# A change to a kernel

A Trainium2 kernel in Tile for eight cores. Each change is traced through the code before it is run; then its result is given, and at the end why.

## The inputs

From the reference program:

~~~python
kernel_name = 'mk_conv_seq_d2_conv_nchw512_r2_19dfc5'
~~~

The reference program's inputs, by name, type and shape, before any split over the cores:

~~~text
x: bfloat16 [16, 256, 32, 32]
L0_conv_gn_w: bfloat16 [256]
L0_conv_gn_b: bfloat16 [256]
L0_conv_qkv_w: bfloat16 [768, 256]
L0_conv_qkv_b: bfloat16 [768]
L0_conv_proj_w: bfloat16 [256, 256]
L0_conv_proj_b: bfloat16 [256]
L1_conv_router_w: bfloat16 [8, 256]
L1_conv_router_b: bfloat16 [8]
L1_conv_w1: bfloat16 [8, 64, 256, 1, 1]
L1_conv_w2: bfloat16 [8, 64, 64, 3, 3]
L1_conv_w3: bfloat16 [8, 256, 64, 1, 1]
L1_conv_g1: bfloat16 [64]
L1_conv_b1: bfloat16 [64]
L1_conv_m1: bfloat16 [64]
L1_conv_v1: bfloat16 [64]
L1_conv_g2: bfloat16 [64]
L1_conv_b2: bfloat16 [64]
L1_conv_m2: bfloat16 [64]
L1_conv_v2: bfloat16 [64]
L1_conv_g3: bfloat16 [256]
L1_conv_b3: bfloat16 [256]
L1_conv_m3: bfloat16 [256]
L1_conv_v3: bfloat16 [256]
~~~

## The kernel

This version passes the check below.

~~~python
import numpy as np
from concourse import mybir, bass
from concourse.libnrt import (PhysicalAddress, get_dma_mask_from_physical,
                              logical_to_physical_core_id)
DT = mybir.dt.bfloat16
F32 = mybir.dt.float32
ALU = mybir.AluOpType
ACT = mybir.ActivationFunctionType
ET = mybir.EngineType
def input_shard_spec():
    return {"x": (("core_a", "core_b", "hbm"), None, None, None)}
def phys_of(logical, node):
    return PhysicalAddress.from_phys(
        logical_to_physical_core_id(logical, node, trn_type="TRN2"), node_id=node)
class Kern:
    def __init__(self, tc, ins, outs):
        self.tc, self.nc, self.ins, self.out = tc, tc.nc, ins, outs[0]
    def evac(self, eng, out, in_, bias=None, relu=False, accum=None):
        nc = self.nc
        if eng == "a":
            func = ACT.Relu if relu else (ACT.Identity if bias is not None else ACT.Copy)
            kw = {}
            if bias is not None:
                kw["bias"] = bias
            if accum is not None:
                kw["accum_out"] = accum
            nc.scalar.activation(out, in_, func, **kw)
        else:
            if bias is None:
                nc.vector.tensor_copy(out, in_)
            elif relu:
                nc.vector.tensor_scalar(out, in_, bias, 0.0, ALU.add, ALU.max)
            elif accum is not None:
                nc.vector.tensor_scalar(out, in_, bias, None, ALU.add, ALU.add, accum_out=accum)
            else:
                nc.vector.tensor_scalar(out, in_, bias, None, ALU.add)
    def setup(self):
        nc, ins, cp = self.nc, self.ins, self.const
        x = ins["x"]
        self.x = [cp.tile([128, 2, 1024], DT, name=f"x{i}") for i in range(2)]
        for t in range(2):
            nc.sync.dma_start(out=self.x[0][:, t], in_=x[0, t * 128:(t + 1) * 128].rearrange("p h w -> p (h w)"))
        eye = nc.inline_tensor(np.eye(128, dtype=np.float32), name="c_eye")
        d64 = (np.arange(128)[:, None] % 64 == np.arange(128)[None, :] % 64).astype(np.float32)
        bd = (np.arange(128)[:, None] // 8 == np.arange(128)[None, :] // 8).astype(np.float32) / 8.0
        d64t = nc.inline_tensor(d64, name="c_d64")
        bdt = nc.inline_tensor(bd, name="c_bd")
        self.ident = cp.tile([128, 128], DT, name="ident")
        self.d64 = cp.tile([128, 128], DT, name="d64")
        self.bd = cp.tile([128, 128], F32, name="bd")
        nc.gpsimd.dma_start(self.ident[:], eye[:])
        nc.gpsimd.dma_start(self.d64[:], d64t[:])
        va = cp.tile([16, 128], DT, name="va")
        vb = cp.tile([64, 128], DT, name="vb")
        qw = cp.tile([128, 6, 256], DT, name="qw")
        nc.scalar.dma_start(out=qw[:], in_=ins["L0_conv_qkv_w"].rearrange("(k p) c -> p k c", p=128))
        nc.scalar.dma_start(out=va[0:2], in_=ins["L0_conv_gn_w"].rearrange("(k c) -> k c", c=128))
        nc.scalar.dma_start(out=va[2:4], in_=ins["L0_conv_gn_b"].rearrange("(k c) -> k c", c=128))
        nc.scalar.dma_start(out=va[4:10], in_=ins["L0_conv_qkv_b"].rearrange("(k c) -> k c", c=128))
        nc.scalar.dma_start(out=va[10:12], in_=ins["L0_conv_proj_b"].rearrange("(k c) -> k c", c=128))
        nc.sync.dma_start(out=self.bd[:], in_=bdt[:])
        nc.sync.dma_start(out=self.x[1][:], in_=x[1].rearrange("(t p) h w -> p t (h w)", p=128))
        pw = cp.tile([128, 2, 256], DT, name="pw")
        nc.sync.dma_start(out=pw[:], in_=ins["L0_conv_proj_w"].rearrange("(k p) c -> p k c", p=128))
        r = 0
        for n in ("g3", "b3", "m3", "v3"):
            nc.sync.dma_start(out=vb[r:r + 2], in_=ins["L1_conv_" + n].rearrange("(k c) -> k c", c=128))
            r += 2
        for n in ("g1", "b1", "m1", "v1", "g2", "b2", "m2", "v2"):
            for h in range(2):
                nc.sync.dma_start(out=vb[r:r + 1, h * 64:(h + 1) * 64], in_=ins["L1_conv_" + n].rearrange("(k c) -> k c", k=1))
            r += 1
        for t in range(2):
            nc.sync.dma_start(out=vb[r:r + 8], in_=ins["L1_conv_router_w"][:, t * 128:(t + 1) * 128])
            r += 8
        nvb = r
        self.rb = cp.tile([1, 8], DT, name="rb")
        nc.sync.dma_start(out=self.rb[:], in_=ins["L1_conv_router_b"].rearrange("(k c) -> k c", k=1))
        w1r = cp.tile([128, 4, 256], DT, name="w1r")
        w2r = cp.tile([128, 4, 576], DT, name="w2r")
        w3r = cp.tile([128, 8, 2, 64], DT, name="w3r")
        nc.sync.dma_start(out=w1r[:], in_=ins["L1_conv_w1"].rearrange("(k e) o i a b -> (e o) k (i a b)", e=2))
        nc.sync.dma_start(out=w2r[:], in_=ins["L1_conv_w2"].rearrange("(k e) o i a b -> (e o) k (i a b)", e=2))
        for t in range(2):
            nc.sync.dma_start(out=w3r[:, :, t], in_=ins["L1_conv_w3"][:, t * 128:(t + 1) * 128].rearrange("e p i a b -> p e (i a b)"))
        self.onesf = cp.tile([128, 128], F32, name="onesf")
        nc.gpsimd.memset(self.onesf[:], 1.0)
        self.onesb = cp.tile([1, 128], DT, name="onesb")
        nc.gpsimd.memset(self.onesb[:], 1.0)
        self.mhalf = cp.tile([128, 8], F32, name="mhalf")
        nc.gpsimd.memset(self.mhalf[:], -0.5)
        wT_ps = [self.psS.tile([128, 1024], DT, name="S", tag="S") for _ in range(2)]
        self.wT = [cp.tile([128, 768], DT, name=f"wT{t}") for t in range(2)]
        for t in range(2):
            for k in (0, 2, 1, 3, 4, 5):
                nc.tensor.transpose(wT_ps[t][:, k * 128:(k + 1) * 128], qw[:, k, t * 128:(t + 1) * 128], self.ident[:])
            self.evac("a", self.wT[t][:], wT_ps[t][:, 0:768])
        va_ps = self.psM.tile([128, 16], DT, name="M", tag="M")
        nc.tensor.transpose(va_ps[:, 0:12], va[0:12], self.ident[0:12, 0:12])
        self.vA = cp.tile([128, 12], F32, name="vA")
        self.evac("v", self.vA[:], va_ps[:, 0:12])
        self.late = (pw, vb, nvb, w1r, w2r, w3r)
    def setup_late(self):
        nc, cp = self.nc, self.const
        pw, vb, nvb, w1r, w2r, w3r = self.late
        pps = self.psM.tile([128, 2, 256], DT, name="M", tag="M")
        self.pT = cp.tile([128, 2, 256], DT, name="pT")
        for t in range(2):
            for k in range(2):
                nc.tensor.transpose(pps[:, t, k * 128:(k + 1) * 128], pw[:, k, t * 128:(t + 1) * 128], self.ident[:])
        self.evac("v", self.pT[:], pps[:])
        yield
        vps = self.psM.tile([128, 64], DT, name="M", tag="M")
        nc.tensor.transpose(vps[:, 0:nvb], vb[0:nvb], self.ident[0:nvb, 0:nvb])
        vB = cp.tile([128, 64], F32, name="vB")
        self.evac("v", vB[:, 0:nvb], vps[:, 0:nvb])
        yield
        self.rwT = cp.tile([128, 16], F32, name="rwT")
        nc.gpsimd.tensor_scalar(self.rwT[:], vB[:, 16:32], 1.0 / 1024.0, 0.0, ALU.mult, ALU.add)
        gv = cp.tile([128, 4, 4], F32, name="gv")
        for i in range(4):
            nc.gpsimd.tensor_copy(gv[:, i, 0:2], vB[:, 2 * i:2 * i + 2])
            nc.gpsimd.tensor_copy(gv[:, i, 2:3], vB[:, 8 + i:9 + i])
            nc.gpsimd.tensor_copy(gv[:, i, 3:4], vB[:, 12 + i:13 + i])
        sc = cp.tile([128, 4], F32, name="bnsc")
        self.bnt = cp.tile([128, 4], F32, name="bnt")
        nc.gpsimd.tensor_scalar(sc[:], gv[:, 3], 1.0, 1e-5, ALU.mult, ALU.add)
        nc.gpsimd.tensor_tensor(sc[:], sc[:], self.mhalf[:, 0:4], ALU.pow)
        nc.gpsimd.tensor_mul(sc[:], sc[:], gv[:, 0])
        nc.gpsimd.tensor_mul(self.bnt[:], sc[:], gv[:, 2])
        nc.gpsimd.tensor_sub(self.bnt[:], gv[:, 1], self.bnt[:])
        yield
        self.w1 = cp.tile([128, 4, 256], DT, name="w1")
        self.w2 = cp.tile([128, 4, 9, 64], DT, name="w2")
        nc.vector.tensor_scalar(self.w1[:], w1r[:], sc[:, 2:3], None, ALU.mult)
        yield
        for k in range(4):
            nc.vector.tensor_scalar(self.w2[:, k], w2r[:, k].rearrange("p (i t) -> p t i", t=9), sc[:, 3:4], None, ALU.mult)
            yield
        w3s = cp.tile([128, 2, 8, 64], DT, name="w3s")
        for t in range(2):
            nc.vector.tensor_scalar(w3s[:, t], w3r[:, :, t], sc[:, t:t + 1], None, ALU.mult)
        yield
        self.w3T = cp.tile([128, 4, 256], DT, name="w3T")
        for k in range(4):
            ps = self.psM.tile([128, 2, 128], DT, name="M", tag="M")
            for t in range(2):
                nc.tensor.transpose(ps[:, t], w3s[:, t, 2 * k:2 * k + 2], self.ident[:])
            self.evac("v", self.w3T[:, k].rearrange("p (t o) -> p t o", t=2), ps[:])
            yield
        self.h1 = [cp.tile([128, 34 * 34 + 8], DT, name=f"h1_{i}") for i in range(2)]
        for i in range(2):
            nc.gpsimd.memset(self.h1[i][:], 0.0)
        yield
    def gn(self, img):
        nc, wp = self.nc, self.work
        x = self.x[img]
        st = wp.tile([128, 2, 2, 6], F32, name="gnst")
        mv = wp.tile([128, 2, 2], F32, name="gnmv")
        for t in range(2):
            for c in range(2):
                nc.vector.bn_stats(st[:, t, c], x[:, t, c * 512:(c + 1) * 512])
            yield
        for t in range(2):
            nc.vector.bn_aggr(mv[:, t], st[:, t])
        m2 = wp.tile([128, 2], F32, name="gnm2")
        nc.vector.tensor_mul(m2[:], mv[:, :, 0], mv[:, :, 0])
        nc.vector.tensor_add(mv[:, :, 1], mv[:, :, 1], m2[:])
        gps = self.psM.tile([128, 2, 2], F32, name="M", tag="M")
        nc.tensor.matmul(gps[:], self.bd[:], mv[:], start=True, stop=True)
        yield
        g = wp.tile([128, 2, 2], F32, name="gng")
        nc.vector.tensor_copy(g[:], gps[:])
        var = wp.tile([128, 2], F32, name="gnvar")
        nc.vector.tensor_mul(var[:], g[:, :, 0], g[:, :, 0])
        nc.vector.tensor_sub(var[:], g[:, :, 1], var[:])
        nc.vector.tensor_scalar(var[:], var[:], 0.0, 1e-5, ALU.max, ALU.add)
        nc.gpsimd.tensor_tensor(var[:], var[:], self.mhalf[:, 0:2], ALU.pow)
        scl = wp.tile([128, 2], F32, name="gnscl")
        sh = wp.tile([128, 2], F32, name="gnsh")
        nc.vector.tensor_mul(scl[:], var[:], self.vA[:, 0:2])
        nc.vector.tensor_mul(sh[:], g[:, :, 0], scl[:])
        nc.vector.tensor_sub(sh[:], self.vA[:, 2:4], sh[:])
        self.xn[img] = xn = wp.tile([128, 2, 1024], DT, name="xn", bufs=2)
        for t in range(2):
            nc.vector.tensor_scalar(xn[:, t], x[:, t], scl[:, t:t + 1], sh[:, t:t + 1], ALU.mult, ALU.add)
            yield
    def qkv(self, img, first):
        nc, wp = self.nc, self.work
        xn = self.xn[img]
        self.q[img] = q = wp.tile([128, 2, 1024], DT, name="q", bufs=2)
        self.k[img] = k = wp.tile([128, 2, 1024], DT, name="k", bufs=2)
        self.v[img] = v = wp.tile([128, 8, 4, 65], DT, name="v", bufs=2)
        nc.gpsimd.memset(v[:, :, :, 64:65], 1.0)
        n = 0
        def proj(dst, oc, mh):
            nonlocal n
            ps = self.psM.tile([128, 512], F32, name="M", tag="M")
            for t in range(2):
                nc.tensor.matmul(ps[:], self.wT[t][:, oc * 128:(oc + 1) * 128], xn[:, t, mh * 512:(mh + 1) * 512],
                                 start=(t == 0), stop=(t == 1))
            self.evac("a" if first and n % 2 else "v", dst[:, oc % 2, mh * 512:(mh + 1) * 512], ps[:],
                      bias=self.vA[:, 4 + oc:5 + oc])
            n += 1
        def vproj(j):
            ps = self.psM.tile([128, 2, 256], F32, name="M", tag="M")
            for i in range(2):
                for t in range(2):
                    nc.tensor.matmul(ps[:, i], xn[:, t, (j + i) * 128:(j + i + 1) * 128], self.wT[t][:, 512:768],
                                     start=(t == 0), stop=(t == 1))
            self.evac("v", v[:, j:j + 2, :, 0:64], ps[:].rearrange("p j (h d) -> p j h d", h=4))
        proj(q, 0, 0)
        proj(k, 2, 0)
        yield
        proj(k, 2, 1)
        yield
        for j in (0, 2, 4, 6):
            vproj(j)
            yield
        proj(q, 1, 0)
        proj(k, 3, 0)
        yield
        proj(k, 3, 1)
        yield
        proj(q, 0, 1)
        yield
        proj(q, 1, 1)
        yield
    def attn_S(self, img, hp, mh, j):
        nc = self.nc
        S = self.psS.tile([128, 2, 512], F32, name="S", tag="S")
        q, k = self.q[img], self.k[img]
        for h in range(2):
            r = slice(h * 64, h * 64 + 64)
            nc.tensor.matmul(S[:, h], k[r, hp, j * 128:(j + 1) * 128], q[r, hp, mh * 512:(mh + 1) * 512],
                             start=True, stop=True)
        P = self.pP.tile([128, 2, 512], DT, name="P")
        nc.scalar.activation(P[:], S[:], ACT.Exp, scale=0.125)
        return P
    def attn_AV(self, img, hp, mh, j, P):
        nc = self.nc
        if j == 0:
            self.av = self.psA.tile([128, 2, 512], F32, name="A", tag="A")
        v = self.v[img]
        for h in range(2):
            for mt in range(4):
                nc.tensor.matmul(self.av[:, h, mt * 65:mt * 65 + 65], P[:, h, mt * 128:(mt + 1) * 128],
                                 v[:, j, hp * 2 + h], start=(j == 0 and mt == 0), stop=(j == 7 and mt == 3))
    def attn_fin(self, img, hp, mh):
        nc, wp = self.nc, self.work
        av = self.av[:, :, 0:260].rearrange("p h (m d) -> p h m d", d=65)
        den = wp.tile([128, 2, 4, 1], F32, name="den", bufs=2)
        nc.vector.reciprocal(den[:], av[:, :, :, 64:65])
        on = wp.tile([128, 4, 2, 64], DT, name="on", bufs=2)
        for h in range(2):
            nc.vector.tensor_tensor(on[:, :, h], av[:, h, :, 0:64], den[:, h].to_broadcast([128, 4, 64]), ALU.mult)
        tp = self.psM.tile([128, 512], DT, name="M", tag="M")
        for mt in range(4):
            nc.tensor.transpose(tp[:, mt * 128:(mt + 1) * 128], on[:, mt], self.ident[:])
        self.evac("v", self.oT[img][:, hp, mh * 512:(mh + 1) * 512], tp[:], bias=self.vA[:, 8 + hp:9 + hp])
    def proj(self, img, mh, tail):
        nc, wp = self.nc, self.work
        oT, x, x1 = self.oT[img], self.x[img], self.x1[img]
        for oc in range(2):
            ps = self.psM.tile([128, 512], F32, name="M", tag="M")
            cols = slice(mh * 512, mh * 512 + 512)
            for t in range(2):
                nc.tensor.matmul(ps[:], self.pT[:, t, oc * 128:(oc + 1) * 128], oT[:, t, cols], start=(t == 0), stop=False)
            nc.tensor.matmul(ps[:], self.ident[:], x[:, oc, cols], start=False, stop=True)
            self.evac("a" if tail and oc else "v", x1[:, oc, cols], ps[:], bias=self.vA[:, 10 + oc:11 + oc],
                      accum=self.pool_[img][:, oc, mh:mh + 1])
            yield
    def conv(self, img, tail):
        nc, wp = self.nc, self.work
        x1, h1 = self.x1[img], self.h1[img]
        pr = wp.tile([128, 4, 8], F32, name="pr")
        for oc in range(2):
            nc.vector.tensor_tensor(pr[:, 2 * oc:2 * oc + 2], self.rwT[:, oc * 8:oc * 8 + 8].unsqueeze(1).to_broadcast([128, 2, 8]),
                                    self.pool_[img][:, oc].unsqueeze(2).to_broadcast([128, 2, 8]), ALU.mult)
        lg = self.psM.tile([128, 8], F32, name="M", tag="M")
        nc.tensor.matmul(lg[:], self.onesb[:], self.rb[:], start=True, stop=False)
        for i in range(4):
            nc.tensor.matmul(lg[:], self.onesf[:], pr[:, i], start=False, stop=(i == 3))
        th = wp.tile([128, 8], F32, name="th")
        nc.scalar.activation(th[:], lg[:], ACT.Tanh, scale=0.5)
        rs = wp.tile([128, 4], F32, name="rs")
        thv = th[:].rearrange("p (k e) -> p e k", e=2)
        for h in range(2):
            r = slice(h * 64, h * 64 + 64)
            nc.vector.tensor_scalar(rs[r], thv[r, h], 0.5, 0.5, ALU.mult, ALU.add)
        R = wp.tile([128, 4, 128], DT, name="R")
        nc.vector.tensor_tensor(R[:], self.d64[:].unsqueeze(1).to_broadcast([128, 4, 128]),
                                rs[:].unsqueeze(2).to_broadcast([128, 4, 128]), ALU.mult)
        yield
        W1 = wp.tile([128, 2, 128], DT, name="W1")
        ps = self.psM.tile([128, 2, 128], F32, name="M", tag="M")
        for t in range(2):
            for k in range(4):
                nc.tensor.matmul(ps[:, t], self.w1[:, k, t * 128:(t + 1) * 128], R[:, k], start=(k == 0), stop=(k == 3))
        self.evac("v", W1[:], ps[:])
        yield
        W2 = wp.tile([128, 6, 64], DT, name="W2")
        w2v = self.w2
        ps = self.psM.tile([128, 6, 64], F32, name="M", tag="M")
        for kh in range(3):
            for k in range(4):
                nc.tensor.matmul(ps[:, kh], w2v[:, k, 3 * kh:3 * kh + 2], R[:, k, 0:64], start=(k == 0), stop=(k == 3))
            yield
        for kh in range(3):
            for k in range(4):
                nc.tensor.matmul(ps[0:64, 3 + kh], w2v[:, k, 3 * kh + 2], R[:, k, 0:64], start=(k == 0), stop=(k == 3))
            yield
        self.evac("v", W2[:, 0:3], ps[:, 0:3])
        self.evac("v", W2[0:64, 3:6], ps[0:64, 3:6])
        W3 = wp.tile([128, 256], DT, name="W3")
        ps = self.psM.tile([128, 256], F32, name="M", tag="M")
        for k in range(4):
            nc.tensor.matmul(ps[:], R[:, k], self.w3T[:, k], start=(k == 0), stop=(k == 3))
        self.evac("v", W3[:], ps[:])
        yield
        h1v = h1[:, 0:34 * 34].rearrange("p (r c) -> p r c", c=34)
        h1s = h1[:, 0:34 * 34 + 1]
        for mh in range(2):
            ps = self.psM.tile([128, 512], F32, name="M", tag="M")
            for t in range(2):
                nc.tensor.matmul(ps[:], W1[:, t], x1[:, t, mh * 512:(mh + 1) * 512], start=(t == 0), stop=(t == 1))
            psv = ps[:].rearrange("p (r c) -> p r c", c=32)
            r0 = 1 + mh * 16
            self.evac("v", h1v[0:64, r0:r0 + 16, 1:33], psv[0:64], bias=self.bnt[0:64, 2:3], relu=True)
            self.evac("a" if tail else "v", h1v[64:128, r0:r0 + 16, 0:32], psv[64:128], bias=self.bnt[64:128, 2:3], relu=True)
            yield
        ps = self.psM.tile([128, 512], F32, name="M", tag="M")
        for i in range(6):
            kh = i % 3
            for c in range(2):
                r0 = kh + 16 * c
                if i < 3:
                    lhsT, rhs = W2[:, kh], h1v[:, r0:r0 + 16, 0:32]
                else:
                    lhsT, rhs = W2[0:64, 3 + kh], h1v[0:64, r0:r0 + 16, 2:34]
                nc.tensor.matmul(ps[c * 64:c * 64 + 64], lhsT, rhs, start=(i == 0), stop=(i == 5))
            yield
        h2 = wp.tile([128, 512], DT, name="h2")
        self.evac("v", h2[:], ps[:], bias=self.bnt[:, 3:4], relu=True)
        yield
        y = self.y[img]
        for oc in range(2):
            pss = [self.psM.tile([128, 512], F32, name="M", tag="M") for _ in range(2)]
            for c in range(2):
                nc.tensor.matmul(pss[c][:], self.ident[:], x1[:, oc, c * 512:(c + 1) * 512], start=True, stop=False)
            for c in range(2):
                r = slice(c * 64, c * 64 + 64)
                nc.tensor.matmul(pss[c][:], W3[r, oc * 128:(oc + 1) * 128], h2[r], start=False, stop=True)
            for c in range(2):
                self.evac("a" if tail and c else "v", y[:, oc, c * 512:(c + 1) * 512], pss[c][:],
                          bias=self.bnt[:, oc:oc + 1], relu=True)
            yield
    def send(self, cc, img):
        nc, tc, out = self.nc, self.tc, self.out
        y, ev = self.y[img], self.every[img]
        for arm in tc.SwitchCoreId([ET.Pool, ET.SP]):
            me = arm.logical % 8
            base = arm.logical - me
            pa0 = phys_of(base, arm.node_id_4)
            if me:
                mask = get_dma_mask_from_physical(arm.pa.phys, pa0.phys)
                for oc in range(2):
                    cc.remote_dma(ev[oc][:, me - 1], y[:, oc], remote_sem=cc.sems[img * 2 + oc], pid=pa0.pnc,
                                  routing_id=pa0.rid, dma_engine_mask=mask)
            else:
                n = sum(bin(get_dma_mask_from_physical(phys_of(base + s, arm.node_id_4).phys, pa0.phys)).count("1")
                        for s in range(1, 8))
                for oc in range(2):
                    ch = slice(oc * 128, oc * 128 + 128)
                    nc.sync.dma_start(out=out[img, ch].rearrange("p h w -> p (h w)"), in_=y[:, oc])
                    cc.wait_inc(cc.sems[img * 2 + oc], n, acquire=[ev[oc][:]])
                    nc.sync.dma_start(out=out[2 + img::2, ch].rearrange("s p h w -> p s (h w)"), in_=ev[oc][:])
    def run(self):
        tc, nc = self.tc, self.nc
        self.xn, self.q, self.k, self.v = {}, {}, {}, {}
        with (tc.sbuf_pool(name="const", bufs=1) as self.const,
              tc.sbuf_pool(name="work", bufs=1) as self.work,
              tc.sbuf_pool(name="pp", bufs=6) as self.pP,
              tc.psum_pool(name="psS", bufs=2) as self.psS,
              tc.psum_pool(name="psA", bufs=1) as self.psA,
              tc.psum_pool(name="psM", bufs=2) as self.psM):
            cp = self.const
            self.oT = [cp.tile([128, 2, 1024], DT, name=f"oT{i}") for i in range(2)]
            self.x1 = [cp.tile([128, 2, 1024], DT, name=f"x1_{i}") for i in range(2)]
            self.y = [cp.tile([128, 2, 1024], DT, name=f"y{i}") for i in range(2)]
            self.pool_ = [cp.tile([128, 2, 2], F32, name=f"pool{i}") for i in range(2)]
            self.every = [[cp.tile([128, 7, 1024], DT, name=f"ev{i}{o}") for o in range(2)] for i in range(2)]
            evs = [e[:] for pair in self.every for e in pair]
            self.setup()
            for _ in self.gn(0):
                pass
            qk = self.qkv(0, True)
            for _ in range(2):
                next(qk)
            def chain(*gens):
                for g in gens:
                    yield from g
            with tc.collective(replica_groups=[list(range(8))], shared_outs=evs, sems=5) as cc:
                passed = cc.remote_sem_update_broadcast(cc.sems[4]).ins
                fill = chain(qk, self.setup_late(), self.gn(1), self._lazy(lambda: self.qkv(1, False)))
                steps = [(i, hp, mh, j) for i in range(2) for mh in range(2) for hp in range(2) for j in range(8)]
                pend = []
                post = []
                def do_av():
                    (i, hp, mh, j), P = pend.pop(0)
                    self.attn_AV(i, hp, mh, j, P)
                    if j == 7:
                        self.attn_fin(i, hp, mh)
                        if hp == 1:
                            post.append(self.proj(i, mh, i == 1 and mh == 1))
                            if mh == 1:
                                post.append(self.conv(i, i == 1))
                                post.append(self._lazy(lambda: self._send(cc, i)))
                for n, s in enumerate(steps):
                    pend.append((s, self.attn_S(*s)))
                    if n == 0:
                        for _ in range(4):
                            next(qk)
                    if len(pend) > 2:
                        do_av()
                    if n < 32:
                        self._adv(fill, 1)
                        if n == 31:
                            self._adv(fill, 1000)
                    if post:
                        if not self._adv(post[0], 1):
                            post.pop(0)
                while pend:
                    do_av()
                while post:
                    self._adv(post.pop(0), 1000)
                cc.wait_inc(cc.sems[4], passed.remote_sem_inc(), acquire=evs)
    def _lazy(self, f):
        yield from f()
    def _send(self, cc, i):
        self.send(cc, i)
        yield
    @staticmethod
    def _adv(g, n):
        for _ in range(n):
            try:
                next(g)
            except StopIteration:
                return False
        return True
def kernel(tc, ins, outs):
    Kern(tc, ins, outs).run()
~~~

## The check

Each version is built for the chip and then run in the instruction-level simulator with its race detector on. The run must end, and the outputs must be finite and agree with the reference within bounds. A version can fail by a data race, a semaphore race, a deadlock, NaN or inf, wrong values, a read of memory that it has not written, or a refusal by the build. The simulator fills memory that was never written with NaN and refuses most reads of bytes that still belong to an earlier tile. Tile gives a tile its slot at its first write; tiles of one tag take their slots in the order in which the code first writes them, while other ready work may be reordered; a deadlock over slots is found when the kernel is built. The race detector takes semaphore waits and drains, with what follows from them, as order. Queue order serves between TensorE's matmuls and transposes, except in the row-tile case below; on another engine it does not order a compute instruction's write after an earlier compute instruction's read, whatever the distance. It also counts as data races, when nothing orders them, two engines on one PSUM bank and 32-partition quadrant, reads included; two matmuls from different row tiles of one tiling mode into one bank and quadrant; and two Pool instructions in which different Q7 cores both read or both write the same 16 partitions, the cores being counted from each operand's start partition. A wait on an engine's compute instruction covers its earlier compute instructions. Most reads of SBUF or PSUM bytes last written under another tensor's name are refused, padding included.

## Change 1, to the kernel above

~~~diff
--- before.py
+++ after.py
@@ -246,18 +246,80 @@
             for mt in range(4):
                 nc.tensor.matmul(self.av[:, h, mt * 65:mt * 65 + 65], P[:, h, mt * 128:(mt + 1) * 128],
                                  v[:, j, hp * 2 + h], start=(j == 0 and mt == 0), stop=(j == 7 and mt == 3))
-    def attn_fin(self, img, hp, mh):
-        nc, wp = self.nc, self.work
+    def attn_norm(self, img, hp, mh, mts=4, av=None, rec=None):
+        nc, wp = self.nc, self.work
+        if rec is None:
+            rec = self.rec[img][:, mh * 2 + hp]
         av = self.av[:, :, 0:260].rearrange("p h (m d) -> p h m d", d=65)
-        den = wp.tile([128, 2, 4, 1], F32, name="den", bufs=2)
-        nc.vector.reciprocal(den[:], av[:, :, :, 64:65])
+        nc.vector.reciprocal(rec, av[:, :, :, 64:65])
         on = wp.tile([128, 4, 2, 64], DT, name="on", bufs=2)
         for h in range(2):
-            nc.vector.tensor_tensor(on[:, :, h], av[:, h, :, 0:64], den[:, h].to_broadcast([128, 4, 64]), ALU.mult)
+            nc.vector.tensor_tensor(on[:, :, h], av[:, h, :, 0:64], rec[:, h].to_broadcast([128, 4, 64]), ALU.mult)
+        return on
+    def attn_tr(self, img, hp, mh, on):
+        nc = self.nc
         tp = self.psM.tile([128, 512], DT, name="M", tag="M")
         for mt in range(4):
             nc.tensor.transpose(tp[:, mt * 128:(mt + 1) * 128], on[:, mt], self.ident[:])
         self.evac("v", self.oT[img][:, hp, mh * 512:(mh + 1) * 512], tp[:], bias=self.vA[:, 8 + hp:9 + hp])
+    def attn_fin(self, img, hp, mh):
+        self.attn_tr(img, hp, mh, self.attn_norm(img, hp, mh))
+    def flag(self, img):
+        nc, wp = self.nc, self.work
+        rec = self.rec[img][:].rearrange("p u h m o -> p (u h m o)")
+        low = wp.tile([128, 32], F32, name="glow")
+        cnt = wp.tile([128, 1], F32, name="gcnt")
+        good = wp.tile([128, 32], F32, name="ggood")
+        nc.vector.tensor_scalar(low[:], rec, 1e25, None, ALU.is_le)
+        nc.vector.scalar_tensor_tensor(good[:], rec, 1e-25, low[:], ALU.is_ge, ALU.mult, accum_out=cnt[:])
+        ps = self.psM.tile([1, 1], F32, name="M", tag="M")
+        nc.tensor.matmul(ps[:], cnt[:], self.onesf[:, 0:1], start=True, stop=True)
+        n = wp.tile([1, 1], mybir.dt.int32, name="gn_ok", bufs=2)
+        nc.vector.tensor_copy(n[:], ps[:])
+        return n
+    def guard_rows(self, img, hp, mh, h, mt, on):
+        nc, wp = self.nc, self.work
+        q, k, v = self.q[img], self.k[img], self.v[img]
+        r = slice(h * 64, h * 64 + 64)
+        m = slice(mh * 512 + mt * 128, mh * 512 + mt * 128 + 128)
+        mx = wp.tile([128, 3], F32, name="gmx")
+        S = [self.psM.tile([128, 512], F32, name="M", tag="M") for _ in range(2)]
+        for c in range(2):
+            nc.tensor.matmul(S[c][:], q[r, hp, m], k[r, hp, c * 512:(c + 1) * 512], start=True, stop=True)
+            nc.vector.tensor_reduce(mx[:, c:c + 1], S[c][:], mybir.AxisListType.X, ALU.max)
+        nc.vector.tensor_tensor(mx[:, 2:3], mx[:, 0:1], mx[:, 1:2], ALU.max)
+        nc.vector.tensor_scalar(mx[:, 2:3], mx[:, 2:3], -0.125, None, ALU.mult)
+        P = wp.tile([128, 8, 128], DT, name="gP")
+        for c in range(2):
+            nc.scalar.activation(P[:, 4 * c:4 * c + 4], S[c][:].rearrange("p (j n) -> p j n", j=4), ACT.Exp,
+                                 scale=0.125, bias=mx[:, 2:3])
+        tp = self.psM.tile([128, 8, 128], DT, name="M", tag="M")
+        for j in range(8):
+            nc.tensor.transpose(tp[:, j], P[:, j], self.ident[:])
+        PT = wp.tile([128, 8, 128], DT, name="gPT")
+        nc.vector.tensor_copy(PT[:], tp[:])
+        av = self.psM.tile([128, 65], F32, name="M", tag="M")
+        for j in range(8):
+            nc.tensor.matmul(av[:], PT[:, j], v[:, j, hp * 2 + h], start=(j == 0), stop=(j == 7))
+        rec = wp.tile([128, 1], F32, name="grec")
+        nc.vector.reciprocal(rec[:], av[:, 64:65])
+        nc.vector.tensor_scalar(on[:, mt, h], av[:, 0:64], rec[:], None, ALU.mult)
+    def guard(self, img):
+        nc, tc, wp = self.nc, self.tc, self.work
+        n = self.flags[img]
+        rv = nc.values_load(n[0:1, 0:1], min_val=0, max_val=4096)
+        with tc.If(rv < 4096):
+            for mh in range(2):
+                for hp in range(2):
+                    on = wp.tile([128, 4, 2, 64], DT, name="on", bufs=2)
+                    for h in range(2):
+                        for mt in range(4):
+                            self.guard_rows(img, hp, mh, h, mt, on)
+                    self.attn_tr(img, hp, mh, on)
+                for _ in self.proj(img, mh, False):
+                    pass
+            for _ in self.conv(img, False):
+                pass
     def proj(self, img, mh, tail):
         nc, wp = self.nc, self.work
         oT, x, x1 = self.oT[img], self.x[img], self.x1[img]
@@ -357,6 +419,7 @@
             yield
     def send(self, cc, img):
         nc, tc, out = self.nc, self.tc, self.out
+        self.guard(img)
         y, ev = self.y[img], self.every[img]
         for arm in tc.SwitchCoreId([ET.Pool, ET.SP]):
             me = arm.logical % 8
@@ -390,6 +453,8 @@
             self.y = [cp.tile([128, 2, 1024], DT, name=f"y{i}") for i in range(2)]
             self.pool_ = [cp.tile([128, 2, 2], F32, name=f"pool{i}") for i in range(2)]
             self.every = [[cp.tile([128, 7, 1024], DT, name=f"ev{i}{o}") for o in range(2)] for i in range(2)]
+            self.rec = [cp.tile([128, 4, 2, 4, 1], F32, name=f"rec{i}") for i in range(2)]
+            self.flags = {}
             evs = [e[:] for pair in self.every for e in pair]
             self.setup()
             for _ in self.gn(0):
@@ -412,6 +477,8 @@
                     if j == 7:
                         self.attn_fin(i, hp, mh)
                         if hp == 1:
+                            if mh == 1:
+                                self.flags[i] = self.flag(i)
                             post.append(self.proj(i, mh, i == 1 and mh == 1))
                             if mh == 1:
                                 post.append(self.conv(i, i == 1))
~~~

### Trace

1. Hunks in order.
 - `attn_fin` is split into `attn_norm` (the reciprocal now goes into `self.rec[img][:, mh * 2 + hp]`; tag "den" disappears) and `attn_tr` (one "M" bank, writes `oT`).
 - `flag` is new: `glow`, `gcnt`, `ggood`, one "M" tile [1,1], int32 `gn_ok` with bufs=2.
 - `guard_rows` is new: `gmx`, `gP`, `gPT`, `grec`, four "M" tiles per call, and it writes `on[:, mt, h]`.
 - `guard` is new: `values_load`, then `tc.If(rv < 4096)` around attention, `proj` and `conv`, which rewrite `oT`, `x1`, `pool_`, `h1`, `y`.
 - `send` calls `self.guard(img)` first.
 - `run` adds `rec0/1` [128,4,2,4,1] F32 and `flags`.
 - `do_av` calls `flag(i)` at j=7, hp=1, mh=1.

2. `attn_norm` shapes. `av[:, :, :, 64:65]` is [128,2,4,1]. `self.rec[img][:, u]` is also [128,2,4,1], with u = 0..3. `rec[:, h]` is [128,4,1], broadcast to [128,4,64] just as `den[:, h]` was. The parameters `mts` and `av` are unused; the local `av` is overwritten from `self.av`. `on` is returned and transposed at once by `attn_fin`, so the order is the old one. Nothing changes for the normal path.

3. Is all of `rec` written before `flag` reads it? The step order is i, mh, hp, j, so for one image u runs 0, 1, 2, 3. `flag(i)` is called directly after `attn_fin(i, 1, 1)`, the writer of u=3. Each u fills 8 floats, 4×8 = 32, and `rearrange("p u h m o -> p (u h m o)")` covers exactly these 32 contiguous floats under the same tensor name. No unwritten byte is read.

4. The count in `flag`. `low` is 1.0 where rec ≤ 1e25. `good` is (rec ≥ 1e-25) × low, with `accum_out=cnt[:]`. Summed along the row this is 32; the matmul `cnt` [128,1] against `onesf[:, 0:1]` gives 128×32 = 4096. fp32 holds 4096 exactly and the copy into int32 keeps it. `min_val=0, max_val=4096` holds. On ordinary inputs a denominator is a sum of 1024 exponentials of moderate arguments, so its reciprocal lies well inside the band and the branch is not entered.
 Would an accumulator that does not add break this? A product per row would give 128, and the branch would be taken. The Trainium skill does not say how this op's accumulator combines elements, so the branch body has to be correct as well. It is traced below.

5. Operands in `flag`. `rec`, `low`, `good` are SBUF F32 starting at partition 0, so the two-input VectorE op has both inputs in one quadrant and the quadrant hang condition is not met. The matmul is fp32 by fp32, M=1, N=1, into one bank; VectorE reads PSUM and writes SBUF. All are legal.

6. "M" slots, bufs=2, when `flag` runs. Step 31 is popped at n=33. `fill` was drained at n=31. `proj(0,0)`, queued at n=17, finished around n=20. So no generator holds an "M" tile across a yield at `flag(0)`. For `flag(1)`, in `while pend`, `post[0]` may be `proj(1,0)`, which evacuates each `ps` before its yield. If `conv(0)` were still between its W2 yields it would hold one slot, and `flag`'s tile would use the other, written and read immediately. No slot cycle appears.

7. When `guard(0)` is traced. `conv(0)` has about 20 yields and starts near n=36, so `send(0)` falls near n=57, with image 1's attention in flight. "S", "P" and `self.av` tiles are live there, but the body uses none of them: `guard_rows` takes only "M" and work tags. Each "M" tile written earlier in the code has all its readers earlier too, so the If never needs a release that comes after it.

8. `guard_rows`, first trip (mh=0, hp=0, h=0, mt=0). `S[0]` and `S[1]` take both slots, [128,512] F32 = 2 KiB each. `q[r, hp, m]` is [64,128] and `k[r, hp, c*512...]` is [64,512], both starting at the same partition. VectorE reduces each; `gmx` columns 0, 1, then 2 are written before being read.
 Does ScalarE's Exp meet VectorE's reduce in the same bank? Exp takes `bias=mx[:, 2:3]`, which follows both reduces, so the reads are ordered by data, apart from Tile's own same-bank serialization.
 `tp` is [128,8,128] in bf16, 2 KiB, one bank; its first write comes after both Exps are in the code, so S[0]'s slot can be released. `av` is the fourth tile and needs S[1]'s slot, also finished. The next call's S tiles wait on the `gPT` copy and on the last read of `av`. No deadlock.

9. Row tiles inside the branch: h changes from 0 to 1 after mt=3. The h=0 S matmuls and the h=1 S matmuls use different row tiles and may land in the same bank. Between them lie reads by VectorE and ScalarE and a `tp` or `av` occupant, so a completion wait stands between the two matmuls. Queue order is not what this rests on. Middle trip (hp=1, h=1, mt=2): r = 64..127, m = 256..383 for mh=0; the same argument holds.

10. Values in the branch. P has query rows m on partitions, with j as the key block; the transpose gives keys on partitions and 128 queries; matmul with `v[:, j, hp*2+h]` (65 columns) gives row sums in column 64. `on[:, mt, h]` is [128,64], and all eight (h, mt) pairs are written before `attn_tr` reads `on`. Subtracting the row maximum makes Exp at most about 1. This is the same softmax.
 Is `q[0]` still alive? q, k, v have bufs=2 and two images, so no third tile takes the slot.

11. The rerun of `proj` and `conv`. Both `mh` are reprojected before `conv`, so both columns of `pool_` are refreshed. `x` is unchanged; `h1` borders stay zero because only the interior is rewritten. Generators are exhausted by `for _ in`. The rewrite of `y` precedes `remote_dma` and `dma_start` in the code, and Tile tracks these accesses.

12. Space. Old tiles: const about 122 KiB (57,344 bytes of `ev`), q/k/v/xn about 32 KiB, P 12 KiB, the rest a few KiB. The additions are `gP` and `gPT`, 2 KiB each, and under 1 KiB of small tiles. That stays far below 208 KiB. PSUM remains 4 + 2 + 2 = 8 banks.

13. Control flow. Conditional blocks are scheduled as one unit; `SwitchCoreId` already sits within the collective. The flag `n` is written by VectorE long before `values_load`; bufs=2 keeps both images' flags apart. Every core evaluates its own flag, and no remote semaphore update is inside the If, so an untaken branch cannot unbalance `cc.sems`. The positional order of `tensor_reduce`'s axis and op is in no printed line and is not guessed at.

14. Weighing. No race, slot cycle, stale read or wrong count was found. The riskiest new access is the `tc.If` body rewriting `y` and `x1` inside the collective; the tracked dependence on `y[img]` ahead of `cc.remote_dma(... y[:, oc] ...)` closes it, and on ordinary inputs the branch is skipped because the count equals 4096. The remaining doubt is a build refusal over the conditional or an operand form. A pass is the forecast.

Verdict before the run: it passes the check (chance of passing: 73 in 100).

### Result

The version passed the check.

## Why change 1 passed

A near version deadlocked:

~~~text
concourse.bass_interp.DeadlockException: Deadlock detected!
Tile P_1419 (needed by I-1411, BassTileConditionalBlock from kernel.py::285) is waiting for a slot of tag 'P' (without tag= or offset=, a tile's tag is its name) of pool 'pp' (bufs=6); only 2 of that tag's slots are held (by P_1364, P_1377), but this control-flow block can't start until as many are free as its body uses.
If the tiles on a line above must be live at the same time, raise bufs= for their tag or give some of them another tag.
Core 0, ins I-2447, BassTileSwitchBlock from kernel.py::420 deadlocked waiting for instruction I-2445, InstTensorScalarPtr from kernel.py::32 to complete in instruction I-2447
[cut]
~~~

From that version to this one:

~~~diff
--- before.py
+++ after.py
@@ -278,7 +278,33 @@
         nc.vector.tensor_copy(n[:], ps[:])
         return n
+    def guard_rows(self, img, hp, mh, h, mt, on):
+        nc, wp = self.nc, self.work
+        q, k, v = self.q[img], self.k[img], self.v[img]
+        r = slice(h * 64, h * 64 + 64)
+        m = slice(mh * 512 + mt * 128, mh * 512 + mt * 128 + 128)
+        mx = wp.tile([128, 3], F32, name="gmx")
+        S = [self.psM.tile([128, 512], F32, name="M", tag="M") for _ in range(2)]
+        for c in range(2):
+            nc.tensor.matmul(S[c][:], q[r, hp, m], k[r, hp, c * 512:(c + 1) * 512], start=True, stop=True)
+            nc.vector.tensor_reduce(mx[:, c:c + 1], S[c][:], mybir.AxisListType.X, ALU.max)
+        nc.vector.tensor_tensor(mx[:, 2:3], mx[:, 0:1], mx[:, 1:2], ALU.max)
+        nc.vector.tensor_scalar(mx[:, 2:3], mx[:, 2:3], -0.125, None, ALU.mult)
+        P = wp.tile([128, 8, 128], DT, name="gP")
+        for c in range(2):
+            nc.scalar.activation(P[:, 4 * c:4 * c + 4], S[c][:].rearrange("p (j n) -> p j n", j=4), ACT.Exp,
+                                 scale=0.125, bias=mx[:, 2:3])
+        tp = self.psM.tile([128, 8, 128], DT, name="M", tag="M")
+        for j in range(8):
+            nc.tensor.transpose(tp[:, j], P[:, j], self.ident[:])
+        PT = wp.tile([128, 8, 128], DT, name="gPT")
+        nc.vector.tensor_copy(PT[:], tp[:])
+        av = self.psM.tile([128, 65], F32, name="M", tag="M")
+        for j in range(8):
+            nc.tensor.matmul(av[:], PT[:, j], v[:, j, hp * 2 + h], start=(j == 0), stop=(j == 7))
+        rec = wp.tile([128, 1], F32, name="grec")
+        nc.vector.reciprocal(rec[:], av[:, 64:65])
+        nc.vector.tensor_scalar(on[:, mt, h], av[:, 0:64], rec[:], None, ALU.mult)
     def guard(self, img):
         nc, tc, wp = self.nc, self.tc, self.work
-        q, k, v = self.q[img], self.k[img], self.v[img]
         n = self.flags[img]
         rv = nc.values_load(n[0:1, 0:1], min_val=0, max_val=4096)
@@ -286,31 +312,9 @@
             for mh in range(2):
                 for hp in range(2):
-                    self.av = self.psA.tile([128, 2, 512], F32, name="A", tag="A")
+                    on = wp.tile([128, 4, 2, 64], DT, name="on", bufs=2)
                     for h in range(2):
-                        r = slice(h * 64, h * 64 + 64)
                         for mt in range(4):
-                            m = slice(mh * 512 + mt * 128, mh * 512 + mt * 128 + 128)
-                            S = self.psS.tile([128, 2, 512], F32, name="S", tag="S")
-                            for c in range(2):
-                                nc.tensor.matmul(S[:, c], q[r, hp, m], k[r, hp, c * 512:(c + 1) * 512],
-                                                 start=True, stop=True)
-                            mx = wp.tile([128, 1], F32, name="gmx")
-                            nc.vector.tensor_reduce(mx[:], S[:].rearrange("p a b -> p (a b)"),
-                                                    mybir.AxisListType.X, ALU.max)
-                            nc.vector.tensor_scalar(mx[:], mx[:], -0.125, None, ALU.mult)
-                            P = self.pP.tile([128, 2, 512], DT, name="P")
-                            nc.scalar.activation(P[:], S[:], ACT.Exp, scale=0.125, bias=mx[:])
-                            tp = self.psM.tile([128, 2, 4, 128], DT, name="M", tag="M")
-                            for j in range(8):
-                                nc.tensor.transpose(tp[:, j // 4, j % 4], P[:, j // 4, (j % 4) * 128:(j % 4 + 1) * 128],
-                                                    self.ident[:])
-                            PT = self.pP.tile([128, 2, 512], DT, name="P")
-                            nc.vector.tensor_copy(PT[:], tp[:].rearrange("p a b c -> p a (b c)"))
-                            for j in range(8):
-                                nc.tensor.matmul(self.av[:, h, mt * 65:mt * 65 + 65],
-                                                 PT[:, j // 4, (j % 4) * 128:(j % 4 + 1) * 128], v[:, j, hp * 2 + h],
-                                                 start=(j == 0), stop=(j == 7))
-                    rec = wp.tile([128, 2, 4, 1], F32, name="grec")
-                    self.attn_tr(img, hp, mh, self.attn_norm(img, hp, mh, rec=rec[:]))
+                            self.guard_rows(img, hp, mh, h, mt, on)
+                    self.attn_tr(img, hp, mh, on)
                 for _ in self.proj(img, mh, False):
                     pass
~~~

The risk was the `tc.If` body, which runs as one unit. The deciding rule comes from the near version's message: a control-flow block "can't start until as many are free as its body uses", counted per tag.

`send(cc, 0)` is reached at n=57. Its post step comes after `do_av` has popped step 55, so `pend` holds steps 56 and 57, two P tiles whose `attn_AV` is written after the block. The near body allocated `P` and `PT` from `self.pP`, 64 tiles of that tag over its 32 trips; the message names two holders, `P_1364` and `P_1377`, of bufs=6, so the four free slots were not enough and the block needed the held ones too. Those two could not be freed first: step 56 opens a new `A` tile, the near body also wrote `A` tiles, which come earlier in the code, and tiles of one tag are first written in code order.

Here the body takes no P, S or A tile. `guard_rows` uses `P = wp.tile([128, 8, 128], DT, name="gP")`, `gPT`, and four `self.psM` tiles with tag "M". At n=57 `conv(0)` is exhausted, and every earlier M tile and every shared work tag (`on`, `pr`, `W1` and the like) has its last reader before the block. Both M slots can therefore be freed without anything that follows the block. The simulator pass says nothing about a chip.

The trace in hindsight. Step 7 decided it: the body uses only "M" and work tags, so the If needs no release that comes after it. Step 13 supplied scheduling as one unit; the rule that a block starts only with enough free slots of each tag went unstated.

False in step 7: "`self.av` tiles are live there". Step 55 has j=7, so `attn_fin` had already read that tile; S is also read inside `attn_S`, leaving only two P tiles held. False in step 6: "`post[0]` may be `proj(1,0)`". That generator is popped at n=61, so `post` is empty in `while pend` when `flag(1)` runs.

The build doubt over the conditional and operand forms is settled. Step 4's view of ordinary denominators and of the accumulator was a guess; whether the branch ran is not shown.

To carry over. When a `tc.If` is placed amid interleaved work, list the tiles still held there whose last readers come after the block, and check that the body allocates none of their pool tags, or that beside the held tiles as many slots of that tag are free as its body uses.
